# A change to a kernel

A Trainium2 kernel in raw Bass. Each change is traced through the code before it is run; then its result is given, and at the end why.

## The inputs

The reference program's inputs, by name, type and shape:

~~~text
x: float32 [3125, 128]
src: int32 [103125]
dst: int32 [103125]
edge_attr_32: float32 [103125, 32]
L0_gnn_W_msg: float32 [128, 128]
L0_gnn_b_msg: float32 [128]
L0_gnn_W_att: float32 [256, 1]
L0_gnn_b_att: float32 [1]
L0_gnn_W_ih: float32 [384, 128]
L0_gnn_b_ih: float32 [384]
L0_gnn_W_hh: float32 [384, 128]
L0_gnn_b_hh: float32 [384]
L0_gnn_gamma: float32 [128]
L0_gnn_beta: float32 [128]
L2_gnn_W_self: float32 [128, 128]
L2_gnn_b_self: float32 [128]
L2_gnn_W1: float32 [128, 128]
L2_gnn_gamma1: float32 [128]
L2_gnn_beta1: float32 [128]
L2_gnn_rm1: float32 [128]
L2_gnn_rv1: float32 [128]
L2_gnn_W2: float32 [128, 128]
L2_gnn_gamma2: float32 [128]
L2_gnn_beta2: float32 [128]
L2_gnn_rm2: float32 [128]
L2_gnn_rv2: float32 [128]
L3_gnn_W_l: float32 [128, 128]
L3_gnn_W_r: float32 [128, 128]
L3_gnn_W_e: float32 [32, 128]
L3_gnn_att: float32 [8, 16]
L3_gnn_bias: float32 [128]
L3_gnn_ln1_g: float32 [128]
L3_gnn_ln1_b: float32 [128]
L3_gnn_ln2_g: float32 [128]
L3_gnn_ln2_b: float32 [128]
L3_gnn_W1: float32 [128, 256]
L3_gnn_b1: float32 [256]
L3_gnn_W2: float32 [256, 128]
L3_gnn_b2: float32 [128]
~~~

## The kernel

This version passes the check below. Parts that the changes do not touch are left out, as marked.

~~~python
from contextlib import ExitStack
import concourse.bass as bass
from concourse import mybir
F32 = mybir.dt.float32
F16 = mybir.dt.float16
BF16 = mybir.dt.bfloat16
I32 = mybir.dt.int32
I16 = mybir.dt.int16
ALU = mybir.AluOpType
ACT = mybir.ActivationFunctionType
AX = mybir.AxisListType
ENGINE = mybir.EngineType
P = 128
# ... lines 14 to 16 left out
ROW = D
TOGETHER_ROWS = 8
# ... lines 19 to 31 left out
class Shapes:
    def __init__(self, n_nodes, n_edges):
        self.n = n_nodes
        self.nb = -(-n_nodes // P)
        self.last = n_nodes - (self.nb - 1) * P
        self.edges = n_edges
        self.tiles = -(-n_edges // P)
        self.quads = -(-self.tiles // 4)
        self.pairs = self.tiles // 2
        assert self.tiles % 2 == 0
        self.w = 5
        self.nc = -(-(n_nodes + 1) // 8) * 8
        self.cut = self.nc // 8
        self.pad_dst = self.nc - 1
        assert self.cut <= 512 and self.nc <= 16384 and self.nb * self.w <= SLOT
        self.windows = self.pad_dst // self.w + 1
        self.fills = -(-self.windows // STRIDE)
        self.csteps = self.tiles + self.windows - 1
        assert self.csteps <= 2048
        self.strides = -(-self.csteps // STRIDE)
        self.groups = -(-(self.pairs + self.nb - 1) // 2)
        self.padded = -(-self.groups // 16) * 16
    def rows(self, b):
        return P if b < self.nb - 1 else self.last
class Signal:
    def __init__(self, sem, base):
        self.sem, self.base, self.n = sem, base, 0
    def up(self, step=1):
        self.n += step
        return self.sem, step
    def at(self, value):
        return self.base + value
class Net:
    def __init__(self, nc, ctx, s, io, out):
        self.nc, self.ctx, self.s, self.io, self.out = nc, ctx, s, io, out
        self.psum = ctx.enter_context(nc.psum_tensor("psum", [P, 8, 512], F32))
        self.bank = [self.psum[:, i, :] for i in range(8)]
        self.names = 0
        self.free = {False: [], True: []}
        self.held = []
    def sb(self, scope, name, shape, dt=F32, side="left"):
        self.names += 1
        return scope.enter_context(self.nc.sbuf_tensor(f"{name}_{self.names}", shape, dt, side=side))
    def dram(self, name, shape, dt=F32):
        return self.nc.dram_tensor(name, shape, dt, kind="Internal").ap()
    def flag(self, name, gathers=False):
        if self.free[gathers]:
            sem, base = self.free[gathers].pop()
        else:
            self.names += 1
            sem, base = self.ctx.enter_context(self.nc.semaphore(f"{name}_{self.names}")), 0
        self.held.append((gathers, Signal(sem, base)))
        return self.held[-1][1]
# ... lines 85 to 87 left out
    def stage_over(self):
        for gathers, x in self.held:
            self.free[gathers].append((x.sem, x.base + x.n))
# ... lines 91 to 93 left out
    def values(self, engine, row, lo, hi, top):
        _, values = self.nc.values_load_multi_w_load_instructions(
            row[:, lo:hi], engines=[engine], min_val=0, max_val=top,
            skip_runtime_bounds_check_because="the tables are clamped to this range on the chip")
        return list(values)
class Registers:
    def __init__(self, k, engine, row, n, top, at_once=8):
        self.k, self.engine, self.row, self.n, self.top, self.at_once = k, engine, row, n, top, at_once
        self.ready = {}
        self.fill(0)
    def fill(self, i):
        if i < self.n:
            hi = min(self.n, i + self.at_once)
            self.ready.update(zip(range(i, hi), self.k.values(self.engine, self.row, i, hi, self.top)))
    def at(self, i):
        if i % self.at_once == 0:
            self.fill(i + self.at_once)
        return self.ready.pop(i)
    def take(self, i):
        self.fill(i + self.at_once)
        return [self.ready.pop(j) for j in range(i, min(i + self.at_once, self.n))]
class Path:
    def __init__(self, k, scope, name, last, every, src_table, dst_table, shift, windows, nsteps):
        self.k, self.last, self.every, self.src_table, self.dst_table = k, last, every, src_table, dst_table
        self.shift, self.windows = shift, windows
        self.tiles, self.width = last.shape[0] // every, src_table.shape[1]
        self.nch = -(-nsteps // P)
        nch, tiles = self.nch, self.tiles
        self.ends = k.sb(scope, name + "_ends", [P, tiles])
        self.win = k.sb(scope, name + "_win", [P, tiles, every], I32)
        self.junk = k.sb(scope, name + "_junk", [P, tiles])
        self.tile = k.sb(scope, name + "_tile", [P, nch])
        self.found, self.base = k.sb(scope, name + "_found", [P, nch]), k.sb(scope, name + "_base", [P, nch])
        self.window = k.sb(scope, name + "_window", [P, nch])
        self.index = k.sb(scope, name + "_index", [P, nch], I32)
        self.src = k.sb(scope, name + "_src", [P, nch, self.width], I32)
        self.dst = k.sb(scope, name + "_dst", [P, nch, self.width], I32)
        self.loaded, self.based = k.flag(name + "_loaded"), k.flag(name + "_based")
        self.indexed = k.flag(name + "_indexed")
        self.fetched = k.flag(name + "_fetched", True)
    def sync(self, e):
        e.dma_start(self.win[:, :, :].rearrange("p t v -> p (t v)"), self.last.partition_broadcast(P)).then_inc(*self.loaded.up(16))
    def ends_of_tiles(self, e, v, c):
        win, ends = self.win[:, :, self.every - 1], self.ends
        e.wait_ge(self.loaded.sem, self.loaded.at(16))
# ... lines 139 to 143 left out
    def find(self, e, v, c, t):
        ends, step = self.ends, c.step[:, 0:self.nch]
        for c in range(self.nch):
            e.wait_ge(v.sem, v.at(t))
            lo, hi = self.open_tiles(c)
            e.tensor_scalar(self.junk[:, lo:hi], ends[:, lo:hi], step[:, c:c + 1], None, ALU.is_lt,
                                     ALU.add, accum_out=self.found[:, c:c + 1]).then_inc(*v.up())
            t = v.n
            e.wait_ge(v.sem, v.at(t))
            e.tensor_scalar(self.index[:, c:c + 1], self.found[:, c:c + 1], float(lo), None, ALU.add).then_inc(*self.indexed.up())
    def vector(self, e, v, c):
        tile, window, step = self.tile, self.window, c.step[:, 0:self.nch]
        e.wait_ge(self.based.sem, self.based.at(self.nch))
        e.tensor_tensor(tile[:, :], self.found[:, :], self.base[:, :], ALU.add).then_inc(*v.up())
# ... lines 158 to 170 left out
    def gpsimd(self, e):
        for c in range(self.nch):
            e.wait_ge(self.indexed.sem, self.indexed.at(c + 1))
            for to, table in ((self.src, self.src_table), (self.dst, self.dst_table)):
                e.indirect_dma_start(
                    to[:, c, :], None, table, bass.IndirectOffsetOnAxis(ap=self.index[:, c:c + 1], axis=0)).then_inc(*self.fetched.up(16))
# ... lines 177 to 179 left out
class CountTables:
    KEEP = 16
    def __init__(self, k, scope):
        s = k.s
        n, cols = s.csteps, s.nb * s.w
        self.k = k
        def sb(name, shape, dt=F32):
            return k.sb(scope, name, shape, dt, "right")
        self.key, self.low = sb("c_key", [P, n + 1], F16), sb("c_low", [P, n + 1], F16)
        self.fetches = -(-s.strides // AHEAD)
        self.words = -(-AHEAD * (STRIDE + 1) // 4) * 4
        self.place = sb("c_place", [1, self.fetches, self.words], I32)
        self.out = sb("c_out", [1, self.fetches * AHEAD], I32)
        self.lows, self.keys = sb("low_table", [P, P, 2], F16), sb("key_table", [P, cols, 2], F16)
    def stage(self, scope):
# ... lines 195 to 199 left out
        def sb(name, shape, dt=F32):
            return k.sb(scope, name, shape, dt)
        self.src, self.dst = sb("src_rows", [P, 2, kb, P], I32), sb("dst_rows", [P, 2, kb, P], I32)
# ... lines 203 to 205 left out
        self.part = sb("part", [P, 2, kb, P], I32)
        self.diff = sb("diff", [P, 4, kb, P], F16)
        self.dst_diff = sb("dst_diff", [P, kb, P])
        self.end, self.ends = sb("end", [P, kb], I32), sb("ends", [P, kb])
        self.before = sb("before", [P, kb, n], F16)
# ... lines 211 to 214 left out
        self.window = sb("c_window", [1, whole], I32)
        self.fill, self.early = sb("c_fill", [1, strides], I32), sb("c_early", [1, strides])
        self.clear, self.pair, self.column = (sb(x, [1, strides], I32) for x in ("c_clear", "c_pair", "c_column"))
# ... lines 218 to 233 left out
    def compared_to(self, c):
        return sum(len(self.compared(a)) for a in range(c + 1))
    def summed_to(self, c, q):
        order = [(0, 3), (0, 2), (1, 3), (1, 2), (0, 0), (0, 1), (1, 0), (1, 1)]
        order += [(2, 3), (2, 2), (3, 3), (2, 0), (2, 1), (3, 2), (3, 0), (3, 1)]
        return order.index((c, q)) + 1
    def gpsimd(self, e):
        for rows in (self.src, self.dst):
# ... lines 242 to 250 left out
    def sync(self, e):
# ... lines 252 to 254 left out
        for rows, of, here in ((self.dst, io["dst_rows"], self.dst_here), (self.src, io["src_rows"], self.src_here)):
            for j in range(2):
                e.dma_start(rows[:, j, 0:kb - 1, :],
                                    of[j:j + full, :].rearrange("(b p) e -> p b e", p=P)).then_inc(*here.up(16))
                e.dma_start(rows[0:last - j, j, kb - 1, :], of[j + full:tiles, :]).then_inc(*here.up(16))
# ... lines 260 to 317 left out
        at, few = self.banks_of(c), hi - lo
# ... lines 319 to 339 left out
        for to, more in ((self.clear, 1), (self.pair, PAIRS - 1)):
# ... lines 341 to 356 left out
    def tensor(self, e, c, q, banks_free):
        kb, bank, (lo, hi) = self.kb, self.k.bank, self.cuts[c]
        to, few = bank[self.banks_of(c) + q], hi - lo
        if q == 3:
            e.wait_ge(self.v.sem, self.v.at(self.numbered))
            e.wait_ge(self.all_ones.sem, self.all_ones.at(sum(self.fixed(a, b) == 1 for a in range(len(self.cuts)) for b in range(kb))))
# ... lines 363 to 389 left out
        for to, of in ((self.lows, self.iota), (self.keys, self.far)):
# ... lines 391 to 400 left out
def tables(k, c):
# ... lines 402 to 406 left out
    with ExitStack() as scope:
        def sb(name, shape, dt=F32):
            return k.sb(scope, name, shape, dt)
        src_pairs, dst_pairs = (io[x].rearrange("(g k) e -> g (k e)", k=2) for x in ("src_rows", "dst_rows"))
        groups = Path(k, scope, "e", io["dst_last"], 2, src_pairs, dst_pairs, 7, s.nb, 2 * s.padded)
        en = groups.nch
        steps = en * P
        k.e_src = k.dram("e_src", (P, 4 * s.padded), I32)
# ... lines 415 to 418 left out
        k.e_regs = k.dram("e_regs", (2, steps), I32)
# ... lines 420 to 424 left out
        srct, relt = sb("srct", [P, steps, 2], I32), sb("relt", [P, steps, 2])
        pair, rowf = sb("pair", [P, 2, en]), sb("rowf", [2 * en, P], I32)
# ... lines 427 to 439 left out
        new_ready, stored = k.flag("new_ready"), k.flag("stored")
# ... lines 441 to 463 left out
        with k.nc.Block() as block:
# ... lines 465 to 561 left out
            def _(e):
# ... lines 563 to 577 left out
                e.dma_start(k.e_src, srct[:, 0:2 * s.padded, :].rearrange("p g k -> p (g k)")).then_inc(*stored.up(16))
                e.dma_start(k.e_rel, relt[:, 0:2 * s.padded, :].rearrange("p g k -> p (g k)")).then_inc(*stored.up(16))
                for q, r in chunks:
                    e.dma_start(rel_rows[q * P:q * P + r, :], rel16[0:r, q, :]).then_inc(*stored.up(16))
                for j in range(2):
                    e.wait_ge(new_ready.sem, new_ready.at(j + 1))
                    for q, r in chunks:
                        e.dma_start(new_rows[j][q * P:q * P + r, :], new16[0:r, j, q, :]).then_inc(*stored.up(16))
                e.wait_ge(ends_moved.sem, ends_moved.at(2))
                e.dma_start(k.e_regs.rearrange("a (c s) -> (a c) s", s=P), rowf[:, :]).then_inc(*stored.up(16))
                e.dma_start(k.e_rows.rearrange("a (c s) -> (a c) s", s=P), rows3[:, :]).then_inc(*stored.up(16))
                e.wait_ge(stored.sem, stored.at(stored.n))
        k.stage_over()
class RowNorm:
    def __init__(self, k, scope):
        s = k.s
        self.stats, self.mv = k.sb(scope, "row_stats", [P, s.nb, 6]), k.sb(scope, "row_mv", [P, s.nb, 2])
        self.rstd, self.nbias = k.sb(scope, "row_rstd", [P, s.nb]), k.sb(scope, "row_nbias", [P, s.nb])
        self.eps = k.sb(scope, "row_eps", [P, 1])
class Norm:
    def __init__(self, k, scope, x, scale=1.0, room=None):
        self.k, self.x, self.scale = k, x, scale
        room = room or RowNorm(k, scope)
        self.stats, self.mv, self.rstd, self.nbias = room.stats, room.mv, room.rstd, room.nbias
        self.moments, self.root, self.factors = (k.flag(x) for x in ("ln_moments", "ln_root", "ln_factors"))
        self.stats_done, self.rows_done = k.flag("ln_stats_done"), k.flag("ln_rows")
# ... lines 604 to 635 left out
class KnownNorm(Norm):
    def __init__(self, k, scope, x, mv):
        s = k.s
        self.k, self.x, self.mv, self.scale = k, x, mv, 1.0
        self.rstd, self.nbias = k.sb(scope, "ln_rstd", [P, s.nb]), k.sb(scope, "ln_nbias", [P, s.nb])
        self.root, self.factors, self.rows_done = k.flag("ln_root"), k.flag("ln_factors"), k.flag("ln_rows")
# ... lines 642 to 645 left out
def load_nodes(k, e, to, loaded):
    s, full = k.s, (k.s.nb - 1) * P
    e.dma_start(to[:, 0:s.nb - 1, :], k.io["x"][0:full, :].rearrange("(b l) f -> l b f", l=P)).then_inc(*loaded.up(16))
    e.dma_start(to[0:s.last, s.nb - 1, :], k.io["x"][full:s.n, :]).then_inc(*loaded.up(16))
def count_matrix(k, c, counts, room, nodes, w_nodes, factors):
    s, w = k.s, k.s.w
    keep, ring, cols = c.KEEP, 3, s.nb * s.w
# ... lines 653 to 655 left out
    with ExitStack() as scope:
        def sb(name, shape, dt=F32):
            return k.sb(scope, name, shape, dt)
        lows = room.bitcast(F16)[:, 0:ring * keep * P].rearrange("p (r n v i) -> p r n v i", r=ring, n=keep // 2, i=2)
        keys = sb("keys", [P, ring, keep // 2, cols, 2], F16)
# ... lines 661 to 663 left out
        loaded, padded, w_loaded = k.flag("nodes_loaded"), k.flag("nodes_padded"), k.flag("message_weights_loaded")
# ... lines 665 to 668 left out
        with k.nc.Block() as block:
            @block.sync
            def _(e):
                e.wait_ge(padded.sem, padded.at(1))
                load_nodes(k, e, nodes, loaded)
# ... lines 674 to 676 left out
            def _(e):
                e.memset(none[:, :], 0.0).then_inc(*consts.up())
                e.memset(nodes[:, s.nb - 1, :], 0.0).then_inc(*padded.up())
                for q in range(chunks):
                    lo, few = q * keep, min(keep, s.csteps + s.csteps % 2 - q * keep)
                    if q >= ring:
                        e.wait_ge(counted.sem, counted.at(min(s.strides, (q - ring + 1) * per)))
                    for to, table, of in ((lows, c.lows, c.low), (keys, c.keys, c.key)):
# ... lines 685 to 687 left out
                        e.tensor_tensor(
                            to[:, q % ring, 0:few // 2, :, :], every.to_broadcast([P, few // 2, wide_of, 2]),
                            of_step.to_broadcast([P, few // 2, wide_of, 2]), ALU.is_equal).then_inc(*hots.up())
                    if q == stats_at:
                        e.wait_ge(loaded.sem, loaded.at(32))
# ... lines 693 to 699 left out
            def _(e):
# ... lines 701 to 709 left out
                for j in range(s.strides):
                    if j % AHEAD == 0:
                        at = j // AHEAD * c.words
                        fetched = k.values(ENGINE.PE, words, at, at + c.words, last_slot)
                    place = fetched[j % AHEAD * STRIDE:(j % AHEAD + 1) * STRIDE]
                    ahead = fetched[AHEAD * STRIDE + j % AHEAD].with_bounds(min_val=0, max_val=(PAIRS - 1) * 1024)
                    to_clear = [flat[:, 512 * i:][:, bass.ds(ahead, 1)] for i in range(2)]
                    to = [flat[:, bass.ds(at, cols)] for at in place]
# ... lines 718 to 725 left out
                    for i in range(j * STRIDE, min(s.csteps, (j + 1) * STRIDE)):
                        hot = (slice(None), i // keep % ring, i % keep // 2, slice(None), i % 2)
# ... lines 728 to 731 left out
            def _(e):
# ... lines 733 to 737 left out
                outs = Registers(k, ENGINE.Activation, c.out[0:1, :], s.strides, (PAIRS << 16) - 1, 8)
                for j in range(s.strides):
# ... lines 740 to 743 left out
                    to, of = columns_of(bass.ds(column, wide)), slots_of(k.psum[:, bass.ds(2 * pair, 2), :])
# ... lines 745 to 764 left out
class MessageWeights:
    def __init__(self, k, scope):
        self.io = k.io
        self.msg, self.dst = k.sb(scope, "w_msg", [P, D + 1]), k.sb(scope, "w_dst", [P, 1])
        self.b_msg, self.b_att = k.sb(scope, "b_msg", [P, D]), k.sb(scope, "b_att", [P, 1])
    def load(self, e, loaded):
        io = self.io
        for to, what in ((self.msg[:, 0:D], io["L0_gnn_W_msg"]), (self.msg[:, D:D + 1], io["L0_gnn_W_att"][0:D, :]),
# ... lines 773 to 775 left out
            e.dma_start(to, what).then_inc(*loaded.up(16))
def layer0_sums(k, x_out, nodes, ht, counts, w, gates):
    s = k.s
    nc, cut = s.nc, s.cut
    ring, parts = 3, 4
    wide = nc // parts
    qd = x_out[:, :, :].rearrange("p b f -> p (b f)")[:, 0:nc]
    with ExitStack() as scope:
        def sb(name, shape, dt=F32):
            return k.sb(scope, name, shape, dt)
        ps_src = sb("ps_src", [P, s.nb])
        att = sb("att", [P, ring, wide])
# ... lines 788 to 792 left out
        sigmoid, weighted, summed, summed_out = (k.flag(x) for x in ("sigmoid", "weighted", "summed", "summed_out"))
# ... lines 794 to 799 left out
        with k.nc.Block() as block:
# ... lines 801 to 805 left out
            def _(e):
# ... lines 807 to 816 left out
                for n in range(steps):
                    i, c = divmod(n, parts)
# ... lines 819 to 821 left out
                    e.tensor_tensor(att[:, n % ring, :], att[:, n % ring, :],
                                                counts[:, i, c * wide:(c + 1) * wide], ALU.mult).then_inc(*weighted.up())
# ... lines 824 to 827 left out
            def _(e):
# ... lines 829 to 832 left out
                for n in range(steps):
                    i, c = divmod(n, parts)
# ... lines 835 to 842 left out
                    if n >= ring:
                        e.wait_ge(summed.sem, summed.at(2 * (n - ring) + 2))
                    e.activation(att[:, n % ring, :], qd[:, c * wide:(c + 1) * wide], ACT.Sigmoid,
# ... lines 846 to 851 left out
            def _(e):
# ... lines 853 to 871 left out
                for n in range(steps):
                    i, c = divmod(n, parts)
# ... lines 874 to 876 left out
                    e.wait_ge(weighted.sem, weighted.at(n + 1))
                    for j in range(2):
                        e.matmul(k.bank[2 * c + j][:, 0:cut], nodes[:, i, :],
                                           att[:, n % ring, j * cut:(j + 1) * cut],
                                           start=i == 0, stop=i == s.nb - 1).then_inc(*summed.up())
        k.stage_over()
class GateWeights:
    def __init__(self, k, scope):
        self.k = k
        self.ih, self.hh = k.sb(scope, "w_ih", [P, 3 * D]), k.sb(scope, "w_hh", [P, 3 * D])
        self.cols = k.sb(scope, "cols", [P, 8])
    def load(self, e, loaded):
        io, cols = self.k.io, self.cols
        for to, what in ((self.ih[:, :], io["L0_gnn_W_ih_t"]), (self.hh[:, :], io["L0_gnn_W_hh_t"]),
                         (cols[:, 0:3], io["L0_gnn_b_ih_t"]), (cols[:, 3:6], io["L0_gnn_b_hh_t"]),
                         (cols[:, 6:7], self.k.column("L0_gnn_gamma")), (cols[:, 7:8], self.k.column("L0_gnn_beta"))):
            e.dma_start(to, what).then_inc(*loaded.up(16))
TOGETHER = 4
class BlockGroups:
    def __init__(self, s):
        self.all = [(lo, min(lo + TOGETHER, s.nb)) for lo in range(0, s.nb, TOGETHER)]
        assert self.all[-1] == (s.nb - 1, s.nb)
# ... lines 899 to 905 left out
        def sb(name, shape, dt=F32):
            return k.sb(scope, name, shape, dt)
# ... lines 908 to 1006 left out
class Mix:
    def __init__(self, k, scope):
        self.scale, self.shift, self.rows = (k.sb(scope, x, [P, D]) for x in ("mix_scale", "mix_shift", "mix_rows"))
        self.ones = k.sb(scope, "mix_ones", [P, 1])
# ... lines 1011 to 1015 left out
    groups = BlockGroups(s).all
    with ExitStack() as scope:
        def sb(name, shape, dt=F32):
            return k.sb(scope, name, shape, dt)
# ... lines 1020 to 1124 left out
class Halves:
    def __init__(self, k, scope, x, halves, rows):
        self.k, self.halves, self.rows = k, halves, rows
        self.norm = Norm(k, scope, x, F16_SCALE)
        self.high, self.low = k.flag("high"), k.flag("low")
# ... lines 1130 to 1147 left out
        rows, q = s.rows(b), first + b
# ... lines 1149 to 1155 left out
class MlpWeights:
    def __init__(self, k, scope):
        self.k = k
        self.cols, self.fac = k.sb(scope, "cols2", [P, 9]), k.sb(scope, "fac", [P, 2, 2])
        self.w = k.sb(scope, "w2", [P, 3, D])
    def flags(self):
        self.loaded, self.roots, self.shifts = (self.k.flag(q) for q in ("mlp_loaded", "norm_roots", "norm_shifts"))
    def sync(self, e):
        names = ["gamma1", "beta1", "rm1", "rv1", "gamma2", "beta2", "rm2", "rv2", "b_self"]
        for j, name in enumerate(names):
            e.dma_start(self.cols[:, j:j + 1], self.k.column("L2_gnn_" + name)).then_inc(*self.loaded.up(16))
        for j, name in enumerate(("W1", "W2", "W_self")):
            e.dma_start(self.w[:, j, :], self.k.io[f"L2_gnn_{name}_t"]).then_inc(*self.loaded.up(16))
    def scalar(self, e):
        e.wait_ge(self.loaded.sem, self.loaded.at(16 * 12))
# ... lines 1171 to 1196 left out
    groups = BlockGroups(s).all
    by_row = k.io["edge_t"].rearrange("i r e -> r i e")
    with ExitStack() as scope:
        def sb(name, shape, dt=F32):
            return k.sb(scope, name, shape, dt)
        halves = [first, second]
        mlp.flags()
        rows = sb("hs", [P, 2, TOGETHER, D])
# ... lines 1205 to 1339 left out
class AttentionRows:
    def __init__(self, k, scope):
        s, self.passing = k.s, ExitStack()
        def sb(name, shape):
            return k.sb(self.passing, name, shape, F32, "right")
        self.k = k
        self.h = k.sb(scope, "h", [P, s.nb, D], F32, "right")
        self.raw, self.att = sb("w_raw", [P, 3, D]), sb("att_rows", [P, D])
        self.cols = sb("cols3", [P, 3])
        self.outer, self.inner = sb("outer_norm", [P, 2, s.nb]), sb("inner_norm", [P, 2, s.nb])
        self.mv = sb("inner_mv", [P, s.nb, 2])
    def flags(self):
        self.loaded, self.outer_root, self.outer_factors, self.rows_done = (self.k.flag(q) for q in (
# ... lines 1353 to 1355 left out
    def sync(self, e):
        k, io = self.k, self.k.io
        for j in range(4):
            e.dma_start(self.raw[j * DE:(j + 1) * DE, 2, :], io["L3_gnn_W_e"]).then_inc(*self.loaded.up(16))
        for to, what in ((self.att[:, :], io["att_row"].partition_broadcast(P)),
# ... lines 1361 to 1363 left out
            e.dma_start(to, what).then_inc(*self.loaded.up(16))
# ... lines 1365 to 1400 left out
def layer2(k, x, rdeg, counts, halves, norm, mlp, ahead):
    s = k.s
    groups = BlockGroups(s).all
# ... lines 1404 to 1406 left out
    with ExitStack() as scope:
        def sb(name, shape, dt=F32):
            return k.sb(scope, name, shape, dt)
        wide = TOGETHER * P
        tmp = sb("tmp", [P, 3, 2, D])
        mt, ht, rows = sb("mt", [P, wide]), sb("ht2", [P, wide]), sb("hs", [P, TOGETHER, D])
# ... lines 1413 to 1423 left out
        with k.nc.Block() as block:
# ... lines 1425 to 1530 left out
            def _(e):
# ... lines 1532 to 1558 left out
                        if t == hi:
                            e.wait_ge(turned.sem, turned.at(hi))
                            if g:
                                e.wait_ge(left.sem, left.at(g))
                            e.tensor_copy(mt[:, 0:n], means_bank[:, 0:n]).then_inc(*moved.up())
                    if t < late:
                        ahead.vector(e, v, t, groups, norm)
                e.wait_ge(ahead.loaded.sem, ahead.loaded.at(16 * 10))
# ... lines 1567 to 1572 stand in the diff
        self.k, self.steps = k, steps
        self.first = over - -(-2 * steps // (4 * ROW))
        self.by_pair = rows[0:1, self.first:over, :].rearrange("o g f -> o (g f)")[:, 0:2 * steps].rearrange(
            "o (a n v) -> o a n v", a=2, v=2)
        def sb(name, shape, dt=F32):
            return k.sb(scope, name, shape, dt)
        self.src, self.regs = sb("src", [P, 4 * s.padded], I32), sb("regs", [1, 2, steps], I32)
        self.place, self.iota, self.rel = sb("place", [P, 16]), sb("iota", [P, P]), sb("rel", [P, 4 * s.padded])
        self.plan = batches(s.groups)
# ... lines 1582 to 1590 stand in the diff
        for to, what in ((self.src[:, :], k.e_src), (self.place[:, :], io["c_step"]), (self.rel[:, :], k.e_rel),
                         (self.regs[:, :, :], k.e_regs[:, 0:steps].rearrange("(o a) n -> o a n", o=1)),
                         (self.iota[:, :], io["c_iota"].partition_broadcast(P)),
                         (self.by_pair[:, :, :, :], k.e_rows[0:2, 0:steps].rearrange("(o a) (n v) -> o a n v", o=1, v=2)),
                         *((self.firsts[:, b.i:b.i + 1], k.e_rows[2, 2 * b.first:2 * b.first + 1].partition_broadcast(HEADS))
                           for b in self.plan[self.even:]),
# ... lines 1597 to 1602 stand in the diff
    s = k.s
    part = 5
    first = max(hi for lo, hi in BlockGroups(s).all if hi + 7 < s.nb + 3)
    late = s.nb - first
    assert 0 < late <= 5 and first >= 18
    k.xl = k.dram("x_l", (s.n, ROW))
    h, raw, att, cols, inner = ahead.h, ahead.raw, ahead.att, ahead.cols, ahead.inner
    with ExitStack() as scope:
        def sb(name, shape, dt=F32):
            return k.sb(scope, name, shape, dt)
        head_of = sb("head_of", [P, HEADS])
        ut, rows = sb("ut", [P, s.nb * P]), sb("ln_rows", [P, s.nb, D])
# ... lines 1615 to 1619 left out
        split = k.flag("x_r_split")
        both = raw[:, 0:2, :].rearrange("p j f -> p (j f)")
        with k.nc.Block() as block:
            @block.sync
            def _(e):
                tables.sync(e)
                for lo in range(0, s.nb, part):
# ... lines 1627 to 1629 left out
                    e.dma_start(k.xl[lo * P:full * P, :].rearrange("(b l) f -> l b f", l=P),
                                                 xl[:, lo:full, :]).then_inc(*tables.stored.up(16))
                    if hi == s.nb:
                        e.dma_start(k.xl[full * P:s.n, :], xl[0:s.last, full, :]).then_inc(*tables.stored.up(16))
            @block.gpsimd
            def _(e):
                e.memset(k.att_heads[:, :], 0.0).then_inc(*blank.up())
                e.memset(w_e[:, :], 0.0).then_inc(*blank.up())
                e.memset(tables.edges[:, :, :], 0.0)
                e.wait_ge(kept_r.sem, kept_r.at(5))
                row_parts.split(e, 0, split)
            @block.scalar
            def _(e):
                def keep(b):
                    e.wait_ge(kept.sem, kept.at(b + 1))
                    e.activation(xr[:, b, :], k.bank[4 + b % 4][:, ROW:2 * ROW], ACT.Copy).then_inc(*kept_r.up())
# ... lines 1646 to 1665 left out
            def _(e):
                for b in range(s.nb + 2):
# ... lines 1668 to 1672 left out
                    if b == 2:
                        e.matmul(k.bank[7][:, 0:ROW], k.edge_sum[:, 0:1].to_broadcast([P, P]), raw[:, 2, :],
                                             start=True, stop=True).then_inc(*mean_sum.up())
                    if b >= 2:
# ... lines 1677 to 1682 left out
                        e.matmul(k.bank[4 + c % 4][:, 0:2 * ROW], ut[:, c * P:(c + 1) * P], both,
                                              start=True, stop=True).then_inc(*projected.up())
            @block.vector
            def _(e):
# ... lines 1687 to 1694 left out
                for b in range(s.nb + 2):
                    if b < s.nb:
                        move(b)
                    if b == 2:
                        e.wait_ge(mean_sum.sem, mean_sum.at(1))
                        e.tensor_scalar(mean[:, :], k.bank[7][:, 0:ROW], 1.0 / s.edges, None, ALU.mult).then_inc(*mean_kept.up())
                    if b >= 2:
                        e.wait_ge(projected.sem, projected.at(b - 1))
                        e.tensor_copy(xl[:, b - 2, :], k.bank[4 + (b - 2) % 4][:, 0:ROW]).then_inc(*kept.up())
# ... lines 1704 to 1715 left out
                    if b == 15:
                        e.wait_ge(ahead.inner_root.sem, ahead.inner_root.at(1))
                        ahead.factors_of(e, v, inner, ahead.mv, first, s.nb).then_inc(*ahead.inner_factors.up())
                    if b == 3:
                        e.tensor_copy(k.att[:, :], att[:, :]).then_inc(*v.up())
                    if b == 4:
                        e.tensor_copy(w_e[0:DE, :], raw[0:DE, 2, :]).then_inc(*v.up())
# ... lines 1723 to 1728 stand in the diff
        self.xr, self.parts = xr, k.sb(scope, "x_r_parts", [P, s.nb, 3, D], BF16)
        self.rest = rest.rearrange("p (b f) -> p b f", f=D)
    def split(self, e, c, done):
        at, rest = slice(5 * c, 5 * c + 5), self.rest
        part = [self.parts[:, at, q, :] for q in range(3)]
        if done.n:
            e.wait_ge(done.sem, done.at(done.n))
        e.tensor_copy(part[0], self.xr[:, at, :]).then_inc(*done.up())
        t = done.n
        e.wait_ge(done.sem, done.at(t))
        e.tensor_tensor(rest[:, :, :], self.xr[:, at, :], part[0], ALU.subtract).then_inc(*done.up())
        t = done.n
        e.wait_ge(done.sem, done.at(t))
        e.tensor_copy(part[1], rest[:, :, :]).then_inc(*done.up())
        t = done.n
        e.wait_ge(done.sem, done.at(t))
        e.tensor_tensor(part[2], rest[:, :, :], part[1], ALU.subtract).then_inc(*done.up())
class OwnLoops:
    def __init__(self, s, rows):
        per = 4 * ROW
        size = (s.nb + 1 + 5) * ROW
        places = -(-size // per)
        self.first = RING - places
        flat = rows[:, self.first:, :].rearrange("p g f -> p (g f)")
        self.xl = flat[:, 0:s.nb * ROW].rearrange("p (b f) -> p b f", f=ROW)
        self.mean = flat[:, s.nb * ROW:(s.nb + 1) * ROW]
        self.z = flat[:, (s.nb + 1) * ROW:size]
class Batch:
    def __init__(self, i, first, n):
        self.i, self.first, self.n = i, first, n
        self.over, self.two, self.lines = first + n, i % 2, n * HEADS
def batches(groups):
    short = []
    full, rest = divmod(groups - sum(short), TOGETHER_ROWS)
    sizes = [TOGETHER_ROWS] * full + [rest] * (rest > 0) + short
    found, first = [], 0
    for i, n in enumerate(sizes):
        found.append(Batch(i, first, n))
        first += n
    return found
def schedule(plan, groups, lag, late):
    slots, u = [], 0
    while u < groups:
        t, due = len(slots), []
        while u < groups and len(due) < (2 if t >= late else 1) and t >= lag:
            if next(b for b in plan if b.first <= u < b.over).over + 6 > t:
                break
            due.append(u)
            u += 1
        slots.append(due)
    return slots
def attention(k, x, h, xr, w_e, acc, rows, own, loops, tables, row_parts):
    s, io, groups = k.s, k.io, k.s.groups
    steps = 2 * s.padded
    ring, slots, edge_slots, deep, lag = RING, 6, EDGE_SLOTS, 4, TOGETHER_ROWS + 6
# ... lines 1784 to 1787 left out
    here = tables.here
    full = (s.nb - 1) * P
    plan = batches(groups)
    due = schedule(plan, groups, lag, groups)
    due.append([])
    begun = {b.first: b for b in plan}
    def batch_at(t, piece):
        return next((b for b in plan if b.over + piece == t), None)
    def batch_of(g):
        return next(b for b in plan if b.first <= g < b.over)
    def adds(u):
        return 2 * (u + 1) + sum(b.first <= u for b in plan)
    def new_rows(b):
        return 16 * 2 * sum(a.two == b.two and a.i <= b.i for a in plan)
    with ExitStack() as scope:
        def sb(name, shape, dt=F32):
            return k.sb(scope, name, shape, dt)
        src, regs, place, iota, rel = tables.src, tables.regs, tables.place, tables.iota, tables.rel
        by_pair, firsts, rows2, loaded, edges = tables.by_pair, tables.firsts, tables.rows2, tables.loaded, tables.edges
        rel_row, hot = sb("rel_row", [P, slots, 4 * P], I16), sb("hot", [P, 2, 4 * P], BF16)
# ... lines 1808 to 1819 left out
        got = [k.flag("rows_got", True) for _ in range(slots)]
        edge_here, rel_here = [k.flag("edges_here") for _ in range(edge_slots)], [k.flag("rel_here") for _ in range(slots // 2)]
        new_here = [k.flag("new_here") for _ in range(2)]
        hots, products, joined, sloped, leaky, alphas = (k.flag(q) for q in (
            "hots", "logit_products", "joined", "sloped", "leaky", "alphas"))
        trials, lines_here, lines_kept, chained = (k.flag(q) for q in (
            "trials", "lines_here", "lines_kept", "chained"))
        carries_here, carried, tops, less, exps = (k.flag(q) for q in (
            "carries_here", "carried", "tops", "alpha_less", "alpha_exp"))
        back = k.flag("turned_back")
# ... lines 1830 to 1836 stand in the diff
            ends = [b.over - 1 for b in plan]
            return [g for g in (t - 2, t - 1) if 0 <= g < groups and (g == t - 1) == (g in ends)]
        def lap(g):
            return 16 * (g // slots + 1)
        def edge_lap(g):
            return 2 * 16 * (g // edge_slots + 1)
        def bank_of(b):
            return k.bank[2 + b.two]
        def alphas_of(b):
            return bank_of(b)[0:b.lines, :]
        def by_head(j, b):
            return k.e_new[j][b.first:b.over, :].rearrange("c (o e) -> c o e", o=1).to_broadcast([b.n, HEADS, 4 * P])
        def rows_at(g):
            return rows[:, g % ring, :]
# ... lines 1851 to 1859 left out
        with k.nc.Block() as block:
            @block.sync
            def _(e):
                e.wait_ge(loaded.sem, loaded.at(here))
                pair = Registers(k, ENGINE.SP, regs[0:1, 0, :], 2 * groups, s.pairs)
                pairs_t = io["edge_t"].rearrange("q (v r) e -> (q v) r e", v=2)
                def rows_of_pair(at):
                    return pairs_t[bass.ds(at, 1), :, :].rearrange("o (t d) e -> d (o t) e", t=2)
                def fetch(g):
                    r, r2, old = g % slots, g % slots // 2, g - slots
                    two = pair.at(2 * g), pair.at(2 * g + 1)
                    if g >= edge_slots:
                        e.wait_ge(products.sem, products.at(g - edge_slots + 1))
                    for j, at in enumerate(two):
                        e.dma_start(edges[0:DE, g % edge_slots, j * 2 * P:(j + 1) * 2 * P].rearrange("d (t e) -> d t e", t=2),
                                    rows_of_pair(at)).then_inc(*edge_here[g % edge_slots].up(16))
                    if g % 2 == 0:
                        if old >= 0:
# ... lines 1878 to 1883 stand in the diff
                        if b.i >= 2:
                            e.wait_ge(less.sem, less.at(3 * (b.i - 1)))
# ... lines 1886 to 1891 stand in the diff
                e.dma_start(xr[0:s.last, s.nb - 1, :], k.xl[full:s.n, :]).then_inc(*own_here.up(16))
                e.wait_ge(own_here.sem, own_here.at(32))
            @block.gpsimd
            def _(e):
                e.wait_ge(loaded.sem, loaded.at(here))
                e.wait_ge(tables.stored.sem, tables.stored.at(tables.stored.n))
                for g in range(groups):
                    r = g % slots
                    if g == tables.first:
                        e.wait_ge(ready.sem, ready.at(1))
                    if g == loops.first:
                        e.wait_ge(owns.sem, owns.at(cuts))
                    if g >= slots:
# ... lines 1905 to 1911 stand in the diff
                            bass.IndirectOffsetOnAxis(ap=src[:, at:at + 1], axis=0)).then_inc(*got[r].up(16))
            @block.tensor
            def _(e):
                def begin(g):
                    two, z = g % 2, z_banks[g % 2]
                    blocks = [block_of.at(2 * g + j) for j in range(2)]
                    due_parts = min(2 * g + 1, s.nb - 1) // 5
                    if due_parts > min(max(2 * g - 1, 0), s.nb - 1) // 5:
                        e.wait_ge(split.sem, split.at(4 * due_parts))
                    e.wait_ge(hots.sem, hots.at(g + 1))
                    if g >= 2:
                        e.wait_ge(leaky.sem, leaky.at(g - 1))
                    for j in range(2):
                        half = slice(j * 2 * P, (j + 1) * 2 * P)
                        for q in range(3):
                            e.matmul(z[:, half], row_parts.parts[:, bass.ds(blocks[j], 1), q, :].rearrange("p o f -> p (o f)"),
                                     hot[:, two, half], start=j + q == 0, stop=False)
                    e.wait_ge(edge_here[g % edge_slots].sem, edge_here[g % edge_slots].at(edge_lap(g)))
                    e.matmul(z, w_e[:, :], edges[:, g % edge_slots, :], start=False, stop=False).then_inc(*products.up())
                def join(g):
                    z = z_banks[g % 2]
                    e.wait_ge(got[g % slots].sem, got[g % slots].at(4 * lap(g)))
                    for j in range(4):
                        final = e.matmul(z[:, j * P:(j + 1) * P], rows_at(g)[:, j * P:(j + 1) * P], k.ident[:, :],
                                         start=False, stop=j == 3, is_transpose=True)
                    final.then_inc(*joined.up())
                def head_sums(g):
                    b = batch_of(g)
                    c = g - b.first
                    low = LINES - HEADS - c * HEADS
                    e.wait_ge(leaky.sem, leaky.at(g + 1))
                    if c == 0 and b.i >= 2:
                        e.wait_ge(less.sem, less.at(3 * (b.i - 2) + 1))
# ... lines 1945 to 1960 left out
                def turn_weights(b):
                    if b.i >= 2:
                        e.wait_ge(weighted.sem, weighted.at(plan[b.i - 2].over))
                        e.wait_ge(filled.sem, filled.at(plan[b.i - 2].over))
# ... lines 1965 to 1973 left out
                def sum_rows(u):
# ... lines 1975 to 1985 left out
                    e.wait_ge(weighted.sem, weighted.at(u + 1))
# ... lines 1987 to 1990 left out
                e.wait_ge(loaded.sem, loaded.at(here))
                block_of = Registers(k, ENGINE.PE, regs[0:1, 1, :], 2 * groups, s.nb - 1)
# ... lines 1993 to 2007 left out
            def _(e):
# ... lines 2009 to 2019 left out
                def slope(g):
                    e.wait_ge(joined.sem, joined.at(g + 1))
# ... lines 2022 to 2041 left out
                e.wait_ge(loaded.sem, loaded.at(here))
# ... lines 2043 to 2055 left out
            def _(e):
# ... lines 2057 to 2060 left out
                e.wait_ge(loaded.sem, loaded.at(here))
# ... lines 2062 to 2067 left out
                block_of = Registers(k, ENGINE.DVE, regs[0:1, 1, :], 2 * groups, s.nb - 1)
                def one_hots(g):
                    e.wait_ge(rel_here[g % slots // 2].sem, rel_here[g % slots // 2].at(lap(g)))
                    if g >= 2:
                        e.wait_ge(products.sem, products.at(g - 1))
                    e.tensor_scalar(hot[:, g % 2, :], rel_row[:, g % slots, :], place[:, 0:1], None, ALU.is_equal).then_inc(*hots.up())
# ... lines 2074 to 2130 left out
                def weigh(u):
# ... lines 2132 to 2135 left out
                    e.tensor_tensor(
# ... lines 2137 to 2139 left out
                        ALU.mult).then_inc(*weighted.up())
                    e.tensor_copy(both[:, at, :, D:].rearrange("p v (q h) -> p q v h", h=HEADS),
                                  turned_of(u)).then_inc(*filled.up())
                def add(u):
                    bank = sum_banks[u % 2]
                    blocks = [acc[:, bass.ds(block_of.at(2 * u + j), 1), :].rearrange("p o f -> p (o f)") for j in range(2)]
# ... lines 2146 to 2155 left out
                def add_bias(i):
                    c, second = divmod(i, 2)
                    to = (x if second else h)[:, 5 * c:5 * c + 5, :]
                    e.tensor_tensor(to, to, rows_of(rows2[:, second, :], 5), ALU.add).then_inc(*v.up())
                def own_logits(c):
                    at = slice(5 * c, 5 * c + 5)
                    z_own = loops.z.rearrange("p (b f) -> p b f", f=ROW)
                    if c:
                        e.wait_ge(owns.sem, owns.at(c))
                    else:
                        e.wait_ge(split.sem, split.at(4 * (cuts - 1)))
                    e.tensor_tensor(z_own, loops.xl[:, at, :], xr[:, at, :], ALU.add).then_inc(*v.up())
# ... lines 2168 to 2188 left out
                for t in range(len(due)):
# ... lines 2190 to 2203 left out
                    if t + 1 < cuts:
                        row_parts.split(e, t + 1, split)
# ... lines 2206 to 2211 left out
def feed_forward(k, x, h, acc, xr, own):
# ... lines 2213 to 2218 left out
    with ExitStack() as scope:
        def sb(name, shape, dt=F32):
            return k.sb(scope, name, shape, dt)
# ... lines 2222 to 2226 left out
        rows, spare = sb("ln_rows", [P, s.nb, D]), sb("spare", [P, 1])
        v, loaded = k.flag("forward_vector"), k.flag("forward_loaded")
# ... lines 2229 to 2232 left out
        widened, gelus, narrowed, done = (k.flag(q) for q in ("widened", "gelus", "narrowed", "forward_done"))
# ... lines 2234 to 2246 left out
        with k.nc.Block() as block:
            @block.sync
            def _(e):
                for to, what in ((w1[:, :], io["L3_gnn_W1"]),
# ... lines 2251 to 2253 left out
                    e.dma_start(to, what).then_inc(*loaded.up(16))
                for p in range(parts):
                    lo, hi = p * per, min((p + 1) * per, s.nb - 1)
                    e.wait_ge(done.sem, done.at(2 * (p + 1)))
# ... lines 2258 to 2261 left out
            def _(e):
# ... lines 2263 to 2313 left out
                def end(p):
                    e.wait_ge(based.sem, based.at(p + 1))
                    for i in range(2):
# ... lines 2317 to 2319 left out
                        e.tensor_tensor(to, to, k.bank[6 + i][:, 0:(hi - lo) * D], ALU.add).then_inc(*done.up())
# ... lines 2321 to 2333 left out
            def _(e):
# ... lines 2335 to 2348 left out
                def gelu(p):
                    for i in range(4 * p, 4 * p + 4):
                        c, j = divmod(i, 2)
# ... lines 2352 to 2356 left out
                e.wait_ge(loaded.sem, loaded.at(16 * 5))
# ... lines 2358 to 2372 left out
            def _(e):
# ... lines 2374 to 2382 left out
                def widen(p):
                    e.wait_ge(moved.sem, moved.at(2 * (p + 1)))
                    for i in range(4 * p, 4 * p + 4):
                        c, j = divmod(i, 2)
# ... lines 2387 to 2390 left out
                def narrow(p):
                    e.wait_ge(gelus.sem, gelus.at(4 * (p + 1)))
                    for i in range(2):
                        lo, hi = piece_of(p, i)
                        if p:
                            e.wait_ge(done.sem, done.at(2 * (p - 1) + i + 1))
# ... lines 2397 to 2401 left out
                e.wait_ge(loaded.sem, loaded.at(16 * 5))
# ... lines 2403 to 2418 left out
def layer3(k, x, norm, ahead):
    s = k.s
    with ExitStack() as scope:
        def sb(name, shape, dt=F32):
            return k.sb(scope, name, shape, dt)
        h, xr, own = ahead.h, sb("x_r", [P, s.nb, ROW]), sb("own", [P, s.nb, HEADS])
        acc, w_e = sb("acc", [P, s.nb, D + 2 * HEADS]), sb("w_e", [P, D])
        k.att, k.att_heads = sb("att", [P, D]), sb("att_heads", [P, LINES - HEADS + P])
        rows = sb("rows", [P, RING, 4 * ROW])
        loops = OwnLoops(s, rows)
        tables = EdgeTables(k, scope, rows, loops.first)
        row_parts = RowParts(k, scope, xr, loops.z)
        project(k, x, norm, ahead, xr, loops.xl, loops.mean, w_e, tables, row_parts)
        ahead.passing.close()
        attention(k, x, h, xr, w_e, acc, rows, own, loops, tables, row_parts)
        feed_forward(k, x, h, acc, xr, own)
def gnn_program(nc, n_nodes, n_edges, io, out):
    with ExitStack() as ctx:
# ... lines 2437 to 2440 left out
        tables(k, c)
# ... lines 2442 to 2488 left out
def kernel(**inputs):
# ... lines 2490 to 2494 left out
    io = {name: nc.dram_tensor(name, a.shape, mybir.dt.from_np(a.dtype), kind="ExternalInput").ap()
# ... lines 2496 to 2500 left out
~~~

## The check

Each version is built for the chip and then run in the instruction-level simulator with its race detector on. The run must end, and the outputs must be finite and agree with the reference within bounds. A version can fail by a data race, a semaphore race, a deadlock, NaN or inf, wrong values, a read of memory that it has not written, or a refusal by the build. The simulator fills memory that was never written with NaN and refuses most reads of bytes that still belong to an earlier tile.

## Change 1, to the kernel above

~~~diff
--- before.py
+++ after.py
@@ -1567,6 +1567,16 @@
         k.stage_over()
 def rows_of(row, blocks):
     return row[:, :].rearrange("p (o f) -> p o f", o=1).to_broadcast([P, blocks, row.shape[1]])
+class SyncRows:
+    def __init__(self, i):
+        self.i = i
+        self.done = 2 + -(-(i + 1) * P // ROWS_A_TURN)
+        self.group = self.done + 2
+def sync_rows(groups):
+    found = [SyncRows(0)]
+    while found[-1].group < groups:
+        found.append(SyncRows(len(found)))
+    return found[:-1]
 class EdgeTables:
     def __init__(self, k, scope, rows, over):
         s, steps = k.s, 2 * k.s.padded
@@ -1582,9 +1592,11 @@
         self.even = sum(b.first == TOGETHER_ROWS * b.i for b in self.plan)
         self.firsts = sb("firsts", [HEADS, len(self.plan)])
         self.rows2 = sb("rows2", [P, 2, D])
+        self.by_sync = sync_rows(s.groups)
+        self.sources, self.landing = sb("sources", [1, len(self.by_sync) * P], I32), sb("landing", [P, 2, ROW])
         self.edges = sb("edges", [P, EDGE_SLOTS, 4 * P])
         self.loaded, self.stored = k.lasting("attention_loaded"), k.lasting("x_l_stored")
-        self.here = 16 * (9 + len(self.plan) - self.even)
+        self.here = 16 * (9 + len(self.plan) - self.even + len(self.by_sync))
     def sync(self, e):
         k, steps = self.k, self.steps
         io = k.io
@@ -1597,6 +1609,10 @@
                          (self.rows2[:, 0, :], io["L3_gnn_bias"].partition_broadcast(P)),
                          (self.rows2[:, 1, :], io["L3_gnn_b2"].partition_broadcast(P))):
             e.dma_start(to, what).then_inc(*self.loaded.up(16))
+        for a in self.by_sync:
+            at = 4 * a.group + 3
+            e.dma_start(self.sources[0:1, a.i * P:(a.i + 1) * P], k.e_src[:, at:at + 1].rearrange("p o -> o p"),
+                        allow_slow_non_contiguous=True).then_inc(*self.loaded.up(16))
         e.dma_start(self.firsts[:, 0:self.even], k.e_rows[2, 0:2 * TOGETHER_ROWS * self.even].rearrange("(i v) -> i v", v=2 * TOGETHER_ROWS)[:, 0]
                     .partition_broadcast(HEADS), allow_slow_non_contiguous=True).then_inc(*self.loaded.up(16))
 def project(k, x, norm, ahead, xr, xl, mean, w_e, tables, row_parts):
@@ -1723,6 +1739,7 @@
         k.stage_over()
 RING = 24
 EDGE_SLOTS = 3
+ROWS_A_TURN = 9
 class RowParts:
     def __init__(self, k, scope, xr, rest):
         s = k.s
@@ -1830,7 +1847,9 @@
         spread, factors, filled, weighted = (k.flag(q) for q in ("spread", "factors", "filled", "weighted"))
         far, hot_scalar = k.flag("apart"), k.flag("hot_by_scalar")
         totals, added = k.flag("totals"), k.flag("added")
-        split = k.flag("x_r_split")
+        split, row_here = k.flag("x_r_split"), k.flag("row_here")
+        by_sync = tables.by_sync
+        lent = [a.group for a in by_sync]
         z_banks, sum_banks = (k.bank[0], k.bank[1]), (k.bank[6], k.bank[7])
         assert 8 * LINES == 512 and 2 * LINES == P
         def summed_in(t):
@@ -1878,6 +1897,24 @@
                             e.wait_ge(hots.sem, hots.at(old + 2))
                         e.dma_start(rel_row[:, r:r + 2, :], k.e_rel_rows[g:g + 2, :]
                                                         .partition_broadcast(P)).then_inc(*rel_here[r2].up(16))
+                def rows_in_turn(g):
+                    for at in range((g - 2) * ROWS_A_TURN, (g - 1) * ROWS_A_TURN):
+                        i, p = divmod(at, P)
+                        if at < 0 or i >= len(by_sync):
+                            continue
+                        if p == 0 and i >= 2:
+                            e.wait_ge(joined.sem, joined.at(by_sync[i - 2].group + 1))
+                        e.dma_start(tables.landing[p:p + 1, i % 2, :], k.xl[bass.ds(source.at(at), 1), :]).then_inc(*row_here.up(16))
+                def place_row(a):
+                    e.wait_ge(row_here.sem, row_here.at(16 * P * (a.i + 1)))
+                    if a.group >= slots:
+                        e.wait_ge(joined.sem, joined.at(a.group - slots + 1))
+                    if a.group >= ring:
+                        e.wait_ge(weighted.sem, weighted.at(a.group - ring + 1))
+                    e.dma_start(rows[:, a.group % ring, 3 * ROW:4 * ROW], tables.landing[:, a.i % 2, :]).then_inc(
+                        *got[a.group % slots].up(16))
+                e.wait_ge(tables.stored.sem, tables.stored.at(tables.stored.n))
+                source = Registers(k, ENGINE.SP, tables.sources[0:1, :], len(by_sync) * P, s.n - 1)
                 for g in range(groups):
                     b = batch_at(g, -1)
                     if b:
@@ -1886,6 +1923,10 @@
                         for j in range(2):
                             e.dma_start(new[0:b.lines, b.two, j, :], by_head(j, b)).then_inc(*new_here[b.two].up(16))
                     fetch(g)
+                    a = next((a for a in by_sync if a.group == g + 2), None)
+                    if a:
+                        place_row(a)
+                    rows_in_turn(g)
                 e.wait_ge(products.sem, products.at(groups))
                 e.wait_ge(tables.stored.sem, tables.stored.at(tables.stored.n))
                 e.dma_start(xr[:, 0:s.nb - 1, :], k.xl[0:full, :].rearrange("(b l) f -> l b f", l=P)).then_inc(*own_here.up(16))
@@ -1905,7 +1946,7 @@
                         e.wait_ge(joined.sem, joined.at(g - slots + 1))
                     if g >= ring:
                         e.wait_ge(weighted.sem, weighted.at(g - ring + 1))
-                    for j in range(4):
+                    for j in range(3 if g in lent else 4):
                         at = 4 * g + j
                         e.indirect_dma_start(
                             rows[:, g % ring, j * ROW:(j + 1) * ROW], None, k.xl,
~~~

### Trace

1. Hunks in order.
 - `SyncRows`, `sync_rows`: a plan of groups whose fourth row set goes through SP.
 - `EdgeTables.__init__`: new `sources` [1, 128·n] I32 and `landing` [P, 2, ROW]; `here` grows by 16 per planned group.
 - `EdgeTables.sync`: one load from `k.e_src` into `sources` per planned group, on `loaded`.
 - `ROWS_A_TURN = 9`.
 - `attention`: semaphore `row_here`; lists `by_sync` and `lent`.
 - SP block: `rows_in_turn`, `place_row`, an earlier wait on `tables.stored`, a second `Registers` table; the loop calls both functions.
 - GpSimd block: three gathers instead of four for lent groups.

2. The plan, by hand. For i=0, `done` is 2 + ceil(128/9) = 17 and `group` is 19. For i=1, ceil(256/9)=29 gives 31 and 33. For i=2, ceil(384/9)=43 gives 45 and 47. `found[:-1]` drops the first entry with `group >= groups`, so each kept group exists. `place_row` runs at g = group − 2 = `done`.

3. Loads and counts. `at = 4 * a.group + 3` is the column that GpSimd's j=3 gather used (`at = 4 * g + j`). Source `[P,1]` turned to [1,128] matches the destination slice. One increment of 16 per entry agrees with `+ len(self.by_sync)` in `here`. SP waits `loaded.at(here)` before `Registers` reads `sources`, so those bytes are written first. `k.e_src` was stored in `tables`, which ends on `stored.at(stored.n)`. This closes.

4. Are all 128 rows of a batch issued before its placement? `rows_in_turn(g)` covers positions 9(g−2) to 9(g−1)−1. At g=1 the positions are negative and skipped; g=2 covers 0..8; g=16 covers 126..134. At g=17 `place_row` comes before `rows_in_turn(17)`, with 135 rows issued, so all 128 of batch 0 are in. For batch 1, g=30 covers 252..260, and placement is at g=31. Issue is early enough. `source.at(at)` pops positions in ascending order without gaps, so the table is consumed correctly.

5. What does the wait on `row_here` prove? Every row transfer does `.then_inc(*row_here.up(16))`, whichever batch it belongs to. `place_row` does `e.wait_ge(row_here.sem, row_here.at(16 * P * (a.i + 1)))`, which is 2048 above the base for batch 0. At that moment 135 transfers have been issued, worth 2160. Rows 128..134 belong to batch 1 (i=1, p=0..6) and go into `landing[:, 1, :]`; they can contribute 112.
 Can those later increments stand in for batch 0? Is there a wait between row 127 and row 128? The only one in `rows_in_turn` is `if p == 0 and i >= 2`, so none at i=1. No wait on `row_here` separates them either. All are SP transfers, and the Trainium skill's DMA page states that completion is not FIFO per issuing engine, and that two transfers in flight sharing a semaphore can pass a wait before the earlier one has landed. Each transfer's source is one row, so k is 1, and SP itself writes 15 of the 16 immediately on issue: the seven later rows give 105 counts without any data.
 So 2048 can be reached while several of rows 0..127 have not landed. The wait can be met by different sets of increments, and `e.dma_start(rows[...], tables.landing[:, a.i % 2, :])` may then read missing rows.

6. Does the next batch repeat it? At g=31, 29·9 = 261 rows are issued and the wait is for 256 rows. Rows 256..260 belong to batch 2 and follow a wait on `joined.at(20)`, which covers group 19 and so only batch 0. Five rows can again make up for missing rows of batch 1. The fault is not an edge case; it appears whenever 9 does not divide 128(i+1).

7. `got` counts. A lent group receives three gathers and one placement, 4·16, which matches `got[g % slots].at(4 * lap(g))`. `place_row` waits `joined.at(a.group - slots + 1)`, so the next lap cannot mix with the previous one. `got` is however made by `k.flag("rows_got", True)`, a pool kept apart for gathers, and SP now increments it also. The Trainium skill does not say that SP and GpSimd transfers may not share a semaphore; it remains a smaller doubt about the build.

8. Ring aliasing. Group 19 uses slot 19. The printed asserts `late <= 5` and `first >= 18`, with blocks taken in fives, point to nb=25: `places` = ceil(31/4) = 8 and `loops.first` = 16. The piece `3*ROW:4*ROW` of slot 19 is then block 15 of `loops.xl`, which `own_logits(3)` reads on VectorE. GpSimd holds `owns.at(cuts)` before group 16; `place_row` has no such wait and holds only `joined.at(14)`. Does `joined` imply those reads? `join(13)` rests on the one-hots of group 13, which may follow `own_logits` on VectorE's queue, but the loop that places those calls is left out. This stays open, as a possible second fault.

9. Deadlock. At g=17 SP waits for group 13 to be joined, and fetches through 17 are already issued. At g=31 it needs `weighted.at(10)`, u=9; the schedule puts u=8 at t=22 (16+6) and u=9 at t=23, behind SP's position. The landing wait at position 256 (g=30) needs `joined.at(20)`, whose group 19 was placed at g=17. No cycle appears.

10. `landing` reuse and `k.xl`. Overwriting half 0 follows the join of group 19, which waited for the placement's increment, so the read is over. SP waits `tables.stored` before reading `k.xl`, as GpSimd does. Space: `sources` costs 512 bytes per entry on each partition; the total cannot be formed with the left-out allocations.

11. Weighing. The step 5 fault is present in the program order itself: a threshold inside a stream of unordered increments on one semaphore. It is reached at SP's g=17, before the placement writes `rows`. The alias in step 8 and the shared gather semaphore in step 7 are only possible. The forecast is a semaphore race at the wait on `row_here`.

Verdict before the run: it fails with a semaphore race (chance of passing: 17 in 100).

### Result

The version failed with a semaphore race.

~~~text
SemaphoreRace: SP (I-25579) waits for semaphore $153 row_here_205 >= 2048, which can be met by SP (I-24385) (incremented it to 16), SP (I-24390) (incremented it to 32), SP (I-24395) (incremented it to 48), SP (I-24400) (incremented it to 64), SP (I-24405) (incremented it to 80), SP (I-24410) (incremented it to 96), SP (I-24415) (incremented it to 112), SP (I-24420) (incremented it to 128), SP (I-24442) (incremented it to 144), SP (I-24458) (incremented it to 160), SP (I-24463) (incremented it to 176), SP (I-24468) (incremented it to 192), SP (I-24473) (incremented it to 208), SP (I-24478) (incremented it to 224), SP (I-24483) (incremented it to 240), SP (I-24488) (incremented it to 256), SP (I-24510) (incremented it to 272), SP (I-24515) (incremented it to 288), SP (I-24549) (incremented it to 304), SP (I-24554) (incremented it to 320), SP (I-24559) (incremented it to 336), SP (I-24564) 
~~~

## Trying a fix

Step 5 found it: the message's wait for `row_here_205 >= 2048` is batch 0's, with rows 128 to 134 uncounted; the printed list is cut. Each `landing` half needs its own semaphore. The missing `owns` wait of step 8 is mended too.

~~~diff
--- before.py
+++ after.py
@@ -1848,5 +1848,5 @@
         far, hot_scalar = k.flag("apart"), k.flag("hot_by_scalar")
         totals, added = k.flag("totals"), k.flag("added")
-        split, row_here = k.flag("x_r_split"), k.flag("row_here")
+        split, row_here = k.flag("x_r_split"), [k.flag("row_here") for _ in range(2)]
         by_sync = tables.by_sync
         lent = [a.group for a in by_sync]
@@ -1905,7 +1905,9 @@
                         if p == 0 and i >= 2:
                             e.wait_ge(joined.sem, joined.at(by_sync[i - 2].group + 1))
-                        e.dma_start(tables.landing[p:p + 1, i % 2, :], k.xl[bass.ds(source.at(at), 1), :]).then_inc(*row_here.up(16))
+                        e.dma_start(tables.landing[p:p + 1, i % 2, :], k.xl[bass.ds(source.at(at), 1), :]).then_inc(*row_here[i % 2].up(16))
                 def place_row(a):
-                    e.wait_ge(row_here.sem, row_here.at(16 * P * (a.i + 1)))
+                    e.wait_ge(row_here[a.i % 2].sem, row_here[a.i % 2].at(16 * P * (a.i // 2 + 1)))
+                    if a.group >= loops.first:
+                        e.wait_ge(owns.sem, owns.at(cuts))
                     if a.group >= slots:
                         e.wait_ge(joined.sem, joined.at(a.group - slots + 1))
~~~

Each wait now counts 128 rows per batch of its parity, exactly those issued. Batch i+2 starts at g=30 or later, after batch i's wait in SP's order, so its increments are safe. The `owns` wait is the one GpSimd holds before group 16, so a cycle is unlikely. One more semaphore is needed, and no more SBUF. The remaining risks are the left-out vector loop and `got`, raised by both SP and GpSimd. Chance of passing: 80 in 100.

The patched version stopped with an error in the simulator.

~~~text
RuntimeError: Attempt to update semaphore #140 rows_got_192 but it's being used by a software dma
~~~

### A second try, on top of the first

The first fault is gone, and one it hid, the doubt of step 7, now shows. Semaphore 140, `rows_got_192`, belongs to `got`, whose flags come from the pool kept for gathers. GpSimd raises it by software DMA, and `place_row` on SP raises it too through `*got[a.group % slots].up(16)`, which the change brought in. The simulator refuses that update. The placement needs a flag of its own, and `join` must wait on both. A lent group then adds 48 to its slot's `got` instead of 64, in that lap and for good: group 19 is slot 1's fourth, so its count is 240 and not 256. Lowering `join`'s count by 16 per lent group so far in the slot supplies this. Batches 0 and 1 place groups 19 and 33, whose `join` waits for 16 and 32.

~~~diff
--- before.py
+++ after.py
@@ -1849,4 +1849,5 @@
         totals, added = k.flag("totals"), k.flag("added")
         split, row_here = k.flag("x_r_split"), [k.flag("row_here") for _ in range(2)]
+        row_placed = k.flag("row_placed")
         by_sync = tables.by_sync
         lent = [a.group for a in by_sync]
@@ -1915,5 +1916,5 @@
                         e.wait_ge(weighted.sem, weighted.at(a.group - ring + 1))
                     e.dma_start(rows[:, a.group % ring, 3 * ROW:4 * ROW], tables.landing[:, a.i % 2, :]).then_inc(
-                        *got[a.group % slots].up(16))
+                        *row_placed.up(16))
                 e.wait_ge(tables.stored.sem, tables.stored.at(tables.stored.n))
                 source = Registers(k, ENGINE.SP, tables.sources[0:1, :], len(by_sync) * P, s.n - 1)
@@ -1974,5 +1975,8 @@
                 def join(g):
                     z = z_banks[g % 2]
-                    e.wait_ge(got[g % slots].sem, got[g % slots].at(4 * lap(g)))
+                    fewer = 16 * sum(a <= g and a % slots == g % slots for a in lent)
+                    e.wait_ge(got[g % slots].sem, got[g % slots].at(4 * lap(g) - fewer))
+                    if g in lent:
+                        e.wait_ge(row_placed.sem, row_placed.at(16 * (lent.index(g) + 1)))
                     for j in range(4):
                         final = e.matmul(z[:, j * P:(j + 1) * P], rows_at(g)[:, j * P:(j + 1) * P], k.ident[:, :],
~~~

Only GpSimd now raises `got`, and only SP raises `row_placed`. A later placement waits for `joined` of a group past the earlier lent one, as in `joined.at(28)` before group 33, so its increment follows the earlier wait in `join`. Gathers of the next lap still follow `joined`. The risks are a left-out wait that counts `got` as before, one more semaphore, and faults in the simulator after the point where it stopped. Chance of passing: 84 in 100.

The patched version passed the check.

The pass bears out two `row_here` flags and `row_placed` together; no hunk was run alone, nor the patched version on a chip. The patch cures both reported faults and keeps the SP route. "The missing `owns` wait of step 8 is mended too" rests on the left-out vector loop: no run showed that wait missing. It may order more than needed.

## Why change 1 failed

The deciding rule is in the message and in the Trainium skill's DMA page: completion is not FIFO per issuing engine, and transfers in flight that share a semaphore can pass an earlier one's wait. An uncounted increment is safe when ordered after the wait, or after the increments counted; batch 1's first rows were ordered after neither. Before the change, each slot's `got` took only GpSimd's gathers, and the next lap's waited for `joined`.

The second rule is the simulator's: a semaphore in use by a software DMA takes no update from SP's transfers. A chip could be harmed by the first fault: `landing` could be copied with stale rows. No chip was run.

The trace in hindsight. The forecast named the first fault rightly, and step 5 decided it. The 112 later increments stand with or without the "105 counts" written at once.

Step 6 says that the fault appears whenever 9 does not divide 128(i+1). That is false for the last planned batch: `i >= len(by_sync)` skips every later position, so no surplus row is issued before its wait.

Step 7's "smaller doubt about the build" was a real second fault, hidden by the first; it stopped the simulator, not the build. Step 8's alias stays open: the patched version adds the wait on `owns`.

To carry over. When a stream of DMAs on one semaphore is waited on at intermediate counts, compare what has been issued by each wait with its threshold: any surplus from a later batch needs its own semaphore, or must be counted in the threshold too, or must be issued after a wait for all of the earlier batch's increments. When a transfer moves from GpSimd to SP, move its completion to a semaphore that no software DMA uses, and recount the old one.
